# A change to a kernel

A Trainium2 kernel in raw Bass. Each change is traced through the code before it is run; then its result is given, and at the end why.

## The inputs

From the reference program:

~~~python
kernel_name = 'mk_gnn_preln_d2_gnn_r32_d6fd5d'
~~~

The reference program's inputs, by name, type and shape:

~~~text
x: float32 [256, 512]
src: int32 [4352]
dst: int32 [4352]
edge_attr_20: float32 [4352, 20]
edge_attr_4: float32 [4352, 4]
edge_weight: float32 [4352]
L0_gnn_weight: float32 [512, 512]
L0_gnn_bias: float32 [512]
L1_gnn_w_in2f_s: float32 [128, 32]
L1_gnn_w_in2f_v: float32 [128, 32]
L1_gnn_W1: float32 [20, 32]
L1_gnn_b1: float32 [32]
L1_gnn_W2: float32 [32, 192]
L1_gnn_b2: float32 [192]
L1_gnn_w_f2o1_s: float32 [64, 128]
L1_gnn_w_f2o1_v: float32 [64, 128]
L1_gnn_w_f2o2_s: float32 [128, 128]
L1_gnn_w_f2o2_v: float32 [128, 128]
~~~

## The kernel

This version passes the check below. Parts that the changes do not touch are left out, as marked.

~~~python
import concourse.bass as bass
from concourse import mybir
from contextlib import ExitStack
def gnn_preln_kernel(nc, x, idx, dst_row, f_t, yr, w0, bias0, w1, w2, b2, w_in, w_o1s, w_o1vt, w_o2s, w_o2v,
                     eye, iota, ident_iota, out):
    fp32 = mybir.dt.float32
    fp32r = mybir.dt.float32r
    bf16 = mybir.dt.bfloat16
    i32 = mybir.dt.int32
    ALU = mybir.AluOpType
    ACT = mybir.ActivationFunctionType
    P = 128
    N, D = x.shape
    NH = N // P
    KD = D // P
    T = dst_row.shape[1] // P
    E = T * P
    TG = 4
    NG = (T + TG - 1) // TG
    F = w1.shape[1] // TG
    B = w_in.shape[0]
    C = 4 * F
    S = 8
    KF = f_t.shape[0]
    RG = 3
    RW = 4
    RY = 6
    POOL_FILTERS = (0, 1, 3, 4)
    LATE = NG - 1
    WARM = 8
    WAVES = ((0, 2), (2, 6), (6, 12), (12, 20), (20, 28), (28, 32), (32, T))
    LN_EPS = 1e-5
    IS3 = 3.0 ** -0.5
    SB = B ** -0.5
    SF = (2 * F) ** -0.5
    def tiles(g):
        return min(TG, T - TG * g)
    ctx = ExitStack()
    with ctx:
        def sb(name, shape, dt=fp32):
            return ctx.enter_context(nc.sbuf_tensor(name, shape, dt))
        def sem(name):
            return ctx.enter_context(nc.semaphore(name))
# ... lines 44 to 46 left out
        f_sb = sb("f_sb", [KF, NG * P])
# ... lines 48 to 56 left out
        o1s_sb = sb("o1s_sb", [2 * F, B])
        o1vt_sb = sb("o1vt_sb", [B, P])
        o2s_sb = sb("o2s_sb", [B, B])
        o2v_sb = sb("o2v_sb", [B, B])
        id_iota = sb("id_iota", [P, P + NH])
        id_sb, iota_c = id_iota[:, 0:P], id_iota[:, P:P + NH]
        eye_sb = sb("eye_sb", [P, NH, N], bf16)
        idp = sb("idp", [P, 2 * T, 2], bf16)
        iota_r = sb("iota_r", [P, N], bf16)
        idb = sb("idb", [P, P], bf16)
        Os = sb("Os", [P, T, N], bf16)
        OdT = sb("OdT", [P, NH, E])
        Od = OdT[:, 0, :].bitcast(bf16).rearrange("p (t n) -> p t n", t=T)
        OsR = sb("OsR", [P, RG, TG, N], fp32r)
        st6 = sb("st6", [P, NH, 6])
        mv1 = sb("mv1", [P, NH, 2])
        h1 = sb("h1", [P, NH, D])
        h1T = sb("h1T", [P, NH, KD, P])
        xb = sb("xb", [P, NH, D])
        ve = sb("ve", [P, NH])
        neghalf = sb("neghalf", [P, 2 * NH])
        CI = sb("CI", [P, NH, N], bf16)
        A = sb("A", [P, NH, N], fp32r)
        deg = sb("deg", [P, 2 * NH])
        scales = sb("scales", [P, 2 * NH])
        dinv, s1 = scales[:, 0:NH], scales[:, NH:2 * NH]
        hW_hi = sb("hW_hi", [P, NH, D], fp32r)
# ... lines 84 to 86 left out
        sq = sb("sq", [P, NH])
        h2, h2T = h1, h1T
        ve2 = sb("ve2", [P, NH])
        s2 = sb("s2", [P, NH])
        H = sb("H", [P, NH, C])
        za = sb("za", [P, NG * P])
        hX = sb("hX", [P, NG * P], fp32r)
        hY = sb("hY", [P, NG * P], fp32r)
# ... lines 95 to 98 left out
        Wsb = w0_sb
        warmup = sb("warmup", [P, 512], bf16)
        WY = sb("WY", [P, RY, TG, S * F])
        late = dst_bc[:].bitcast(fp32)
        M = late[:, 0:RG * TG * S * F].rearrange("p (o b t n) -> p o b t n", o=RG, b=2, t=TG)
# ... lines 104 to 107 left out
        wc_sb = sb("wc_sb", [P, B])
# ... lines 109 to 112 left out
        bank = [ctx.enter_context(nc.psum_tensor(f"bank{i}", [P, 512], fp32)) for i in range(8)]
        bT = bank[2][:, :].bitcast(bf16)
        (d_x, d_idx, d_iota, d_dst, d_f, d_yr, d_w0, d_b0, d_w1, d_w2, d_b2, d_win, d_o1s, d_o1v, d_o2s, d_o2v, d_id,
         d_eye, d_out) = [sem("dma_" + n) for n in
                         "x idx iota dst f yr w0 b0 w1 w2 b2 win o1s o1v o2s o2v id eye out".split()]
        names = ("half warmup idp idb st mv1 ve h1 tp1 h1T hW "
                 "onehot adj CI CT A degve scales hW_hi hW_lo L0 xb x1 "
                 "h2 neg_h2 tp2 h2T sq ve2 s2 H Hs "
                 "z zabs zexp zln hT hhi hXlo hYlo w2hi w2lo ones b2r b2p W Wsb "
                 "y WYp WYd OdT OsR "
                 "G part prod MA MB MhA MhB MlA MlB MlA_late MlB_late scat "
                 "scatA aggA aggT wc wcs o1 os1 ta te tl rl os1T fin os2 ov o")
        q = {n: sem("s_" + n) for n in names.split()}
        def wave(t):
            return next(i for i, (t0, t1) in enumerate(WAVES) if t0 <= t < t1) + 1
        zb = (bank[2], bank[3], bank[7])
        gbank = (bank[0], bank[1], bank[7])
        fbank = [bank[i] for i in (3, 2, 0, 1, 3, 2, 3, 2, 3)]
        def weighted(g):
            own = [i for i in range(NG) if (i in POOL_FILTERS) == (g in POOL_FILTERS)]
            return q["WYp" if g in POOL_FILTERS else "WYd"], own.index(g) + 1
        def weight_filters(eng, wait_ge, g):
            t0, n = TG * g, tiles(g)
            w = Wsb[:, g % RW, 0:n * P].rearrange("p (t k f) -> p t k f", t=n, k=4)
            wy = WY[:, g % RY, 0:n, :].rearrange("p t (k f) -> p t k f", k=S)
            yv = y[:, t0:t0 + n, 1:4].unsqueeze(3).broadcast_to((P, n, 3, F))
            y0 = y[:, t0:t0 + n, 0:1].unsqueeze(3).broadcast_to((P, n, 2, F))
            wait_ge(q["Wsb"], g + 1)
            wait_ge(q["y"], 1)
            eng.tensor_tensor(wy[:, :, 0:8:4, :], w[:, :, 0:2, :], y0, ALU.mult)
            eng.tensor_tensor(wy[:, :, 1:4, :], w[:, :, 2:3, :].broadcast_to((P, n, 3, F)), yv, ALU.mult)
            eng.tensor_tensor(wy[:, :, 5:8, :], w[:, :, 3:4, :].broadcast_to((P, n, 3, F)), yv,
                              ALU.mult).then_inc(weighted(g)[0], 1)
        block = ctx.enter_context(nc.Block())
        @block.sync
        def _(sp):
            sp.dma_start(idx_sb[:], idx).then_inc(d_idx, 16)
            sp.dma_start(x_sb[:, :, :], x.rearrange("(a p) d -> p a d", p=P)).then_inc(d_x, 16)
            sp.dma_start(w0_sb[:, :, :], w0.rearrange("(k p) n -> p k n", p=P)).then_inc(d_w0, 16)
            sp.dma_start(b0_sb[:], bias0.broadcast_to((P, D))).then_inc(d_b0, 16)
            sp.dma_start(win_sb[:], w_in).then_inc(d_win, 16)
            sp.dma_start(o1s_sb[:], w_o1s).then_inc(d_o1s, 16)
            sp.dma_start(dst_bc[:], dst_row.broadcast_to((P, E))).then_inc(d_dst, 16)
            sp.dma_start(o1vt_sb[:], w_o1vt).then_inc(d_o1v, 16)
            sp.dma_start(o2s_sb[:], w_o2s).then_inc(d_o2s, 16)
            sp.dma_start(o2v_sb[:], w_o2v).then_inc(d_o2v, 16)
            for a in range(NH):
                sp.wait_ge(q["ov"], a + 1)
                sp.dma_start(out[a * P:(a + 1) * P, B:], o_sb[:, a, B:]).then_inc(d_out, 16)
            sp.wait_ge(d_out, 16 * (NH + 1))
        @block.scalar
        def _(act):
            act.dma_start(iota_r[:], iota).then_inc(d_iota, 16)
            act.dma_start(w1_sb[:], w1).then_inc(d_w1, 16)
            act.dma_start(f_sb[:], f_t).then_inc(d_f, 16)
            act.dma_start(id_iota[:], ident_iota).then_inc(d_id, 16)
            act.dma_start(w2_sb[:], w2).then_inc(d_w2, 16)
            act.dma_start(b2_sb[:], b2).then_inc(d_b2, 16)
            act.dma_start(yr_sb[:, :, :], yr).then_inc(d_yr, 16)
            act.dma_start(eye_sb[:, :, :], eye).then_inc(d_eye, 16)
            nc.scalar.preload_act_table_set("natural_log_exp_and_others")
            def absolute(c):
                lo, hi = 512 * c, min(512 * (c + 1), NG * P)
                act.wait_ge(q["z"], c + 1)
                nc.scalar.activation(za[:, lo:hi], zb[c][:, 0:hi - lo], ACT.Abs).then_inc(q["zabs"], 1)
            absolute(0)
            for a in range(NH):
                act.wait_ge(q["tp1"], a + 1)
                nc.scalar.activation(h1T[:, a, :, :], bank[(6, 1)[a]][:, :], ACT.Copy).then_inc(q["h1T"], 1)
            absolute(1)
            absolute(2)
            act.wait_ge(d_w2, 16)
            nc.scalar.activation(w2_hi[:], w2_sb[:], ACT.Copy).then_inc(q["w2hi"], 1)
            act.wait_ge(q["zabs"], 3)
            nc.scalar.activation(za[:], za[:], ACT.Exp, scale=-1.0).then_inc(q["zexp"], 1)
            act.wait_ge(q["zexp"], 1)
            act.wait_ge(q["half"], 1)
            nc.scalar.activation(za[:], za[:], ACT.Ln, bias=warm[:, 0:1], scale=0.5).then_inc(q["zln"], 1)
            act.wait_ge(q["hT"], 3)
            nc.scalar.activation(hX[0:64, :], za[0:64, :], ACT.Copy).then_inc(q["hhi"], 1)
            nc.scalar.activation(hY[64:128, :], za[64:128, :], ACT.Copy).then_inc(q["hhi"], 1)
            def scatter_onehots(g):
                t0, n = TG * g, tiles(g)
                act.wait_ge(q["onehot"], wave(t0 + n - 1))
                if g >= RG:
                    act.wait_ge(q["scat"], g - RG + 1)
                nc.scalar.activation(OsR[:, g % RG, 0:n, :], Os[:, t0:t0 + n, :], ACT.Copy).then_inc(q["OsR"], 1)
            scatter_onehots(0)
            scatter_onehots(1)
            def filters_out(g):
                act.wait_ge(q["W"], g + 1)
                if g == 0:
                    act.wait_ge(q["hW"], NH)
                if g >= RW:
                    act.wait_ge(*weighted(g - RW))
                n = tiles(g)
                nc.scalar.activation(Wsb[:, g % RW, 0:n * P], fbank[g][:, 0:n * P], ACT.Copy).then_inc(q["Wsb"], 1)
            act.wait_ge(q["scales"], 1)
            for a in range(NH):
                act.wait_ge(q["hW"], a + 1)
                nc.scalar.activation(hW_hi[:, a, :], bank[a][:, :], ACT.Copy, scale=s1[:, a:a + 1]).then_inc(q["hW_hi"], 1)
            act.wait_ge(q["x1"], 1)
            nc.scalar.activation(h2[:, 0, :], x1[:, 0, :], ACT.Identity, bias=xsum[:, 0:1],
                                 scale=-float(D)).then_inc(q["neg_h2"], 1)
            for a in range(NH):
                act.wait_ge(q[("neg_h2", "h2")[a]], 1)
                if a > 0:
                    act.wait_ge(q["sq"], a)
                nc.scalar.activation(za[:, 0:D], h2[:, a, :], ACT.Square, accum_out=sq[:, a:a + 1]).then_inc(q["sq"], 1)
            for g in range(4):
                filters_out(g)
            act.wait_ge(q["s2"], 1)
            for a in range(NH):
                act.wait_ge(q["H"], a + 1)
                nc.scalar.activation(H[:, a, :], bank[6 + a][:, 0:C], ACT.Copy, scale=s2[:, a:a + 1]).then_inc(q["Hs"], 1)
            filters_out(4)
            scatter_onehots(2)
            filters_out(5)
            for g in range(NG):
                n = tiles(g)
                o = g % RG
                act.wait_ge(q["MB"], g + 1)
                if g >= RG:
                    act.wait_ge(q["scat"], g - RG + 1)
                nc.scalar.activation(Mh[:, o, 1, 0:n, :], M[:, o, 1, 0:n, :], ACT.Copy).then_inc(q["MhB"], 1)
                act.wait_ge(q["MA"], g + 1)
                nc.scalar.activation(Mh[:, o, 0, 0:n, :], M[:, o, 0, 0:n, :], ACT.Copy).then_inc(q["MhA"], 1)
                if g == 1:
                    act.wait_ge(q["wc"], 1)
                    nc.scalar.activation(wc_sb[:], bank[6][:, 0:B], ACT.Copy, scale=SF * SB).then_inc(q["wcs"], 1)
                if RG <= g + 1 < NG:
                    scatter_onehots(g + 1)
                if g in (0, 1, 3):
                    filters_out({0: 6, 1: 7, 3: 8}[g])
            act.wait_ge(q["scat"], NG)
            nc.scalar.activation(aggT[:, 1, :], bank[5][:, 0:N], ACT.Copy).then_inc(q["aggT"], 1)
            act.wait_ge(q["os1"], 1)
            nc.scalar.activation(ta[:], bank[2][:, 0:N], ACT.Abs, scale=SF).then_inc(q["ta"], 1)
            act.wait_ge(q["ta"], 1)
            nc.scalar.activation(te[:], ta[:], ACT.Exp, scale=-1.0).then_inc(q["te"], 1)
            act.wait_ge(q["te"], 1)
            nc.scalar.activation(ta[:], te[:], ACT.Ln, bias=warm[:, 0:1], scale=0.5).then_inc(q["tl"], 1)
# ... lines 255 to 257 left out
        def _(pool):
            nc.gpsimd.memset(warm[:], 0.5).then_inc(q["half"], 1)
            nc.gpsimd.memset(neghalf[:], -0.5).then_inc(q["half"], 1)
            nc.gpsimd.memset(ones[:], 1.0).then_inc(q["ones"], 1)
            nc.gpsimd.memset(scratch[:], 4.0).then_inc(q["half"], 1)
            pool.wait_ge(q["half"], 3)
            nc.gpsimd.tensor_tensor(scratch[:], scratch[:], neghalf[:], ALU.pow).then_inc(q["half"], 1)
            pool.wait_ge(d_b2, 16)
            nc.gpsimd.tensor_copy(b2p[:], b2_sb[:]).then_inc(q["b2p"], 1)
            pool.wait_ge(q["b2p"], 1)
            nc.gpsimd.tensor_tensor(b2r[:], b2_sb[0:64, :], b2p[0:64, :], ALU.subtract).then_inc(q["b2r"], 1)
            pool.wait_ge(q["b2r"], 1)
            nc.gpsimd.tensor_copy(b2p[0:64, :], b2r[:]).then_inc(q["b2p"], 1)
            pool.wait_ge(q["b2p"], 2)
            nc.gpsimd.tensor_tensor(b2p[0:32, :], b2r[0:32, :], b2p[0:32, :], ALU.subtract).then_inc(q["b2p"], 1)
            pool.wait_ge(q["b2p"], 3)
            pool.wait_ge(q["degve"], 1)
            pool.wait_ge(q["half"], 2)
            nc.gpsimd.tensor_tensor(scales[:], deg[:], neghalf[:], ALU.pow).then_inc(q["scales"], 1)
            pool.wait_ge(d_b0, 16)
            pool.wait_ge(d_x, 16)
            nc.gpsimd.tensor_tensor(xb[:, :, :], x_sb[:, :, :], b0_sb[:].unsqueeze(1).broadcast_to((P, NH, D)),
                                    ALU.add).then_inc(q["xb"], 1)
            pool.wait_ge(d_yr, 16)
            nc.gpsimd.tensor_tensor(y[:, :, :], yr_sb[:, :, 0:4], yr_sb[:, :, 4:5].broadcast_to((P, T, 4)),
                                    ALU.mult).then_inc(q["y"], 1)
            weight_filters(nc.gpsimd, pool.wait_ge, 0)
            pool.wait_ge(q["sq"], NH)
            nc.gpsimd.tensor_scalar(ve2[:], sq[:], B / D, LN_EPS * D * D * B, ALU.mult, ALU.add).then_inc(q["ve2"], 1)
            pool.wait_ge(q["ve2"], 1)
            nc.gpsimd.tensor_tensor(s2[:], ve2[:], neghalf[:, 0:NH], ALU.pow).then_inc(q["s2"], 1)
            weight_filters(nc.gpsimd, pool.wait_ge, 1)
            weight_filters(nc.gpsimd, pool.wait_ge, 3)
            weight_filters(nc.gpsimd, pool.wait_ge, 4)
            for g in range(LATE):
                n = tiles(g)
                o = g % RG
                pool.wait_ge(q["MhB"], g + 1)
                if g >= RG:
                    pool.wait_ge(q["scat"], g - RG + 1)
                nc.gpsimd.tensor_tensor(Ml[:, o, 1, 0:n, :], M[:, o, 1, 0:n, :], Mh[:, o, 1, 0:n, :].bitcast(fp32),
                                        ALU.subtract).then_inc(q["MlB"], 1)
                if g < LATE - 1:
                    pool.wait_ge(q["MhA"], g + 1)
                    nc.gpsimd.tensor_tensor(Ml[:, o, 0, 0:n, :], M[:, o, 0, 0:n, :], Mh[:, o, 0, 0:n, :].bitcast(fp32),
                                            ALU.subtract).then_inc(q["MlA"], 1)
        @block.vector
        def _(dve):
            def onehots(w):
                t0, t1 = WAVES[w]
                n = t1 - t0
                nodes = iota_r[:].rearrange("p (h k) -> p h k", k=2).unsqueeze(1).broadcast_to((P, n, P, 2))
                for first, into in ((0, Os), (T, Od)):
                    of_edge = idp[:, first + t0:first + t1, :].unsqueeze(2).broadcast_to((P, n, P, 2))
                    last = nc.vector.tensor_tensor(into[:, t0:t1, :].rearrange("p t (h k) -> p t h k", k=2), nodes, of_edge,
                                                   ALU.is_equal)
                last.then_inc(q["onehot"], 1)
            nc.vector.memset(warmup[:], 0.0).then_inc(q["warmup"], 1)
            dve.wait_ge(d_idx, 16)
            nc.vector.tensor_copy(idp[:, :, :], idx_sb[:, :].unsqueeze(2).broadcast_to((P, 2 * T, 2))).then_inc(q["idp"], 1)
# ... lines 318 to 322 left out
            for a in range(NH):
                nc.vector.bn_stats(st6[:, a, :], x_sb[:, a, :]).then_inc(q["st"], 1)
                dve.wait_ge(q["st"], a + 1)
                nc.vector.bn_aggr(mv1[:, a, :], st6[:, a, :]).then_inc(q["mv1"], 1)
                dve.wait_ge(q["mv1"], a + 1)
                nc.vector.tensor_scalar(h1[:, a, :], x_sb[:, a, :], mv1[:, a, 0:1], 0.0, ALU.subtract,
                                        ALU.max).then_inc(q["h1"], 1)
            nc.vector.tensor_scalar(ve[:], mv1[:, :, 1], LN_EPS, None, ALU.add).then_inc(q["ve"], 1)
            onehots(2)
            onehots(3)
            dve.wait_ge(d_id, 16)
            nc.vector.tensor_copy(idb[:], id_sb).then_inc(q["idb"], 1)
            dve.wait_ge(q["w2hi"], 1)
            nc.vector.tensor_tensor(w2_lo[:], w2_sb[:], w2_hi[:].bitcast(fp32), ALU.subtract).then_inc(q["w2lo"], 1)
            dve.wait_ge(d_o1s, 16)
            nc.vector.tensor_scalar(o1s_sb[F:2 * F, :], o1s_sb[F:2 * F, :], IS3, None, ALU.mult).then_inc(q["o1"], 1)
            dve.wait_ge(q["zln"], 1)
            for c in range(3):
                lo, hi = 512 * c, min(512 * (c + 1), NG * P)
                nc.vector.scalar_tensor_tensor(za[:, lo:hi], zb[c][:, 0:hi - lo], 0.0, za[:, lo:hi],
                                               ALU.max, ALU.add).then_inc(q["hT"], 1)
            onehots(4)
            onehots(5)
            onehots(6)
            dve.wait_ge(q["adj"], 1)
            dve.wait_ge(d_eye, 16)
            for a in range(NH):
                nc.vector.scalar_tensor_tensor(CI[:, a, :], bank[4 + a][:, 0:N], 1.0, eye_sb[:, a, :], ALU.min,
                                               ALU.add).then_inc(q["CI"], 1)
            dve.wait_ge(q["CT"], 1)
            for a in range(NH):
# ... lines 354 to 359 left out
            def node_onehots(a, c):
                lo, hi = c * E // 2, (c + 1) * E // 2
                nc.vector.tensor_scalar(OdT[:, a, lo:hi], dst_bc[:, lo:hi], iota_c[:, a:a + 1], None,
                                        ALU.is_equal).then_inc(q["OdT"], 1)
            dve.wait_ge(q["hhi"], 2)
            nc.vector.tensor_tensor(hX[64:128, :], za[0:64, :], hX[0:64, :].bitcast(fp32), ALU.subtract).then_inc(q["hXlo"], 1)
            for a in range(NH):
                dve.wait_ge(q["hW_hi"], a + 1)
                nc.vector.scalar_tensor_tensor(hW_lo[:, a, :], bank[a][:, :], s1[:, a:a + 1],
                                               hW_hi[:, a, :].bitcast(fp32), ALU.mult, ALU.subtract).then_inc(q["hW_lo"], 1)
            nc.vector.tensor_tensor(hY[0:64, :], za[64:128, :], hY[64:128, :].bitcast(fp32), ALU.subtract).then_inc(q["hYlo"], 1)
            dve.wait_ge(d_dst, 16)
            node_onehots(0, 0)
            dve.wait_ge(q["xb"], 1)
            for a in range(NH):
                dve.wait_ge(q["L0"], a + 1)
                nc.vector.scalar_tensor_tensor(x1[:, a, :], bank[4 + a][:, :], dinv[:, a:a + 1], xb[:, a, :], ALU.mult,
                                               ALU.add, accum_out=xsum[:, a:a + 1]).then_inc(q["x1"], 1)
            dve.wait_ge(q["x1"], 2)
            nc.vector.tensor_scalar(h2[:, 1, :], x1[:, 1, :], float(D), xsum[:, 1:2], ALU.mult,
                                    ALU.subtract).then_inc(q["h2"], 1)
            for a in range(NH):
                dve.wait_ge(q["tp2"], a + 1)
                nc.vector.tensor_scalar(h2T[:, a, :, :], bank[6 + a][:, :].rearrange("p (k n) -> p k n", k=KD),
                                        (-1.0, 1.0)[a], 0.0, ALU.mult, ALU.max).then_inc(q["h2T"], 1)
            node_onehots(1, 0)
            node_onehots(0, 1)
            node_onehots(1, 1)
            weight_filters(nc.vector, dve.wait_ge, 2)
            for g in range(NG):
                n, o = tiles(g), g % RG
                G = gbank[o][:, 0:n * C].rearrange("p (t c f) -> p t c f", t=n, c=4)
# ... lines 392 to 405 left out
                nc.vector.tensor_tensor(mA[:, :, 0:4:2, :], sn.broadcast_to((P, n, 2, F)), wy[:, :, 0:2, :], ALU.mult)
                nc.vector.tensor_tensor(mA[:, :, 3, :], G[:, :, 1, :], wy[:, :, 4, :], ALU.mult).then_inc(q["prod"], 1)
                dve.wait_ge(q["part"], g + 1)
                nc.vector.tensor_reduce(mA[:, :, 1, :], tc.rearrange("p t c f -> p t f c"), mybir.AxisListType.X,
                                        ALU.add).then_inc(q["MA"], 1)
                if 1 <= g <= 4:
                    weight_filters(nc.vector, dve.wait_ge, g + 4)
            for g, b, rounded, left in ((LATE - 1, 0, "MhA", "MlA_late"), (LATE, 0, "MhA", "MlA_late"),
                                        (LATE, 1, "MhB", "MlB_late")):
                o, n = g % RG, tiles(g)
# ... lines 416 to 438 left out
        def _(pe):
# ... lines 440 to 442 left out
            def adjacency(ts):
                for t in ts:
                    pe.wait_ge(q["onehot"], wave(t))
                    for a in range(NH):
                        last = nc.tensor.matmul(bank[4 + a][:, 0:N], Os[:, t, a * P:(a + 1) * P], Od[:, t, :],
                                                start=(t == 0), stop=(t == T - 1))
                if t == T - 1:
                    last.then_inc(q["adj"], 1)
            adjacency(range(0, 2))
            pe.wait_ge(d_f, 16)
            pe.wait_ge(d_w1, 16)
            def hidden(c):
                lo, hi = 512 * c, min(512 * (c + 1), NG * P)
                nc.tensor.matmul(zb[c][:, 0:hi - lo], w1_sb[:], f_sb[:, lo:hi], start=True, stop=True).then_inc(q["z"], 1)
            hidden(0)
            adjacency(range(2, 6))
            hidden(1)
            pe.wait_ge(d_id, 16)
            for a in range(NH):
                pe.wait_ge(q["h1"], a + 1)
                for k in range(KD):
                    last = nc.tensor.transpose(bank[(6, 1)[a]][:, k * P:(k + 1) * P], h1[:, a, k * P:(k + 1) * P], id_sb)
                last.then_inc(q["tp1"], 1)
                if a == 0:
                    adjacency(range(6, 9))
            hidden(2)
            pe.wait_ge(d_w0, 16)
            def first_layer(a, k0, k1):
                pe.wait_ge(q["h1T"], a + 1)
                for k in range(k0, k1):
                    last = nc.tensor.matmul(bank[a][:, :], h1T[:, a, k, :], w0_sb[:, k, :], start=(k == 0), stop=(k == KD - 1))
                if k1 == KD:
                    last.then_inc(q["hW"], 1)
            def filters(g):
                n = tiles(g)
                if g == 0:
                    pe.wait_ge(q["hXlo"], 1)
                    pe.wait_ge(q["hYlo"], 1)
                    pe.wait_ge(q["w2lo"], 1)
                    pe.wait_ge(q["b2p"], 3)
                    pe.wait_ge(q["ones"], 1)
                if g == 1:
                    pe.wait_ge(q["A"], NH)
                before = [i for i in range(g) if fbank[i] is fbank[g]]
                if before:
                    pe.wait_ge(q["Wsb"], before[-1] + 1)
                ps = fbank[g][:, 0:n * P]
                nc.tensor.matmul(ps, ones[:], b2p[:].unsqueeze(1).broadcast_to((96, n, P)), start=True, stop=False)
                for i, stack in enumerate((hX, hY)[0:n // 2]):
                    for part in (w2_hi, w2_lo):
                        last = nc.tensor.matmul(ps[:, 2 * P * i:2 * P * (i + 1)], stack[:, g * P:(g + 1) * P], part[:],
                                                start=False, stop=(2 * i + 2 == n and part is w2_lo))
                last.then_inc(q["W"], 1)
            adjacency(range(9, 12))
            first_layer(0, 0, KD)
            adjacency(range(12, T))
            first_layer(1, 0, 1)
            pe.wait_ge(q["idb"], 1)
            pe.wait_ge(q["CI"], NH)
            for a in range(NH):
                for b in range(NH):
                    last = nc.tensor.transpose(bT[:, a * N + b * P:a * N + (b + 1) * P], CI[:, b, a * P:(a + 1) * P], idb[:])
            last.then_inc(q["CT"], 1)
            first_layer(1, 1, KD)
            for p, (part, ready) in enumerate(((hW_hi, "hW_hi"), (hW_lo, "hW_lo"))):
                for b in range(NH):
                    pe.wait_ge(q[ready], b + 1)
                    for a in range(NH):
                        last = nc.tensor.matmul(bank[4 + a][:, :], A[:, b, a * P:(a + 1) * P], part[:, b, :],
                                                start=(b == 0 and p == 0), stop=(b == NH - 1 and p == 1))
                        if b == NH - 1 and p == 1:
                            last.then_inc(q["L0"], 1)
            filters(0)
            filters(1)
            filters(2)
            def transposes(a):
                pe.wait_ge(q[("neg_h2", "h2")[a]], 1)
                for k in range(4):
                    src = h2[:, a, 0:B] if k == 0 else h2[:, a, B:].rearrange("p (b c) -> p c b", c=3)[:, k - 1, :]
                    last = nc.tensor.transpose(bank[6 + a][:, k * P:(k + 1) * P], src, id_sb)
                last.then_inc(q["tp2"], 1)
            def node_channels(a):
                pe.wait_ge(q["h2T"], a + 1)
                for k in range(4):
                    w = win_sb[:, 0:F] if k == 0 else win_sb[:, F:2 * F]
                    last = nc.tensor.matmul(bank[6 + a][:, k * F:(k + 1) * F], h2T[:, a, k, :], w, start=True, stop=True)
                last.then_inc(q["H"], 1)
            transposes(0)
            transposes(1)
            filters(3)
            pe.wait_ge(d_win, 16)
            node_channels(0)
            node_channels(1)
            filters(4)
            filters(5)
            def gather(g):
                if g == 0:
                    pe.wait_ge(q["OdT"], NH)
                    pe.wait_ge(q["Hs"], NH)
                if (TG * g + tiles(g)) * P > E // 2:
                    pe.wait_ge(q["OdT"], 2 * NH)
                if gbank[g % RG] in fbank:
                    pe.wait_ge(q["Wsb"], max(i for i in range(NG) if fbank[i] is gbank[g % RG]) + 1)
                if g >= RG:
                    pe.wait_ge(q["prod"], g - RG + 1)
                for j in range(tiles(g)):
                    t = TG * g + j
                    for a in range(NH):
                        last = nc.tensor.matmul(gbank[g % RG][:, j * C:(j + 1) * C], OdT[:, a, t * P:(t + 1) * P], H[:, a, :],
                                                start=(a == 0), stop=(a == NH - 1))
                last.then_inc(q["G"], 1)
            def scatter(g):
                pe.wait_ge(q["OsR"], g + 1)
                for b in (1, 0) if g < LATE else (0, 1):
                    if g == LATE:
                        pe.wait_ge(q[("MlA_late", "MlB_late")[b]], 2 - b)
                    elif (g, b) == (LATE - 1, 0):
                        pe.wait_ge(q["MlA_late"], 1)
                    else:
                        pe.wait_ge(q[("MlA", "MlB")[b]], g + 1)
                    for j in range(tiles(g)):
                        t = TG * g + j
                        for part in (Mh, Ml):
                            last = nc.tensor.matmul(bank[4 + b][:, 0:N], part[:, g % RG, b, j, :], OsR[:, g % RG, j, :],
                                                    start=(t == 0 and part is Mh), stop=(t == T - 1 and part is Ml))
                    if g == LATE and b == 0:
                        last.then_inc(q["scatA"], 1)
                last.then_inc(q["scat"], 1)
            LAG = 2
            for g in range(NG + LAG):
                if g < NG:
                    gather(g)
                    if g in (0, 1, 3):
                        filters({0: 6, 1: 7, 3: 8}[g])
                if g == LAG:
                    pe.wait_ge(d_o1v, 16)
                    pe.wait_ge(d_o2v, 16)
                    nc.tensor.matmul(bank[6][:, 0:B], o1vt_sb[:], o2v_sb[:], start=True, stop=True).then_inc(q["wc"], 1)
                if g >= LAG:
                    scatter(g - LAG)
            pe.wait_ge(q["aggA"], 1)
            pe.wait_ge(q["o1"], 1)
            nc.tensor.matmul(bank[2][:, 0:N], o1s_sb[:], aggT[0:64, 0, :], start=True, stop=True).then_inc(q["os1"], 1)
            pe.wait_ge(q["aggT"], 1)
            pe.wait_ge(q["wcs"], 1)
# ... lines 588 to 598 left out
def kernel(x, src, dst, edge_attr_20, edge_attr_4, edge_weight, L0_gnn_weight, L0_gnn_bias, L1_gnn_w_in2f_s,
# ... lines 600 to 606 left out
    P, TG = 128, 4
    E, R = g["edge_attr_20"].shape
    F = g["L1_gnn_W1"].shape[1]
    T = E // P
    NG = -(-T // TG)
    N = g["x"].shape[0]
    def edges_on_partitions(a):
        return np.ascontiguousarray(np.moveaxis(a.reshape(T, P, *a.shape[1:]), 0, 1))
# ... lines 615 to 631 left out
    eye = np.zeros((P, N // P, N), bf)
# ... lines 633 to 657 left out
    args = [nc.dram_tensor(k, v.shape, mybir.dt.from_np(v.dtype), kind="ExternalInput").ap() for k, v in arrays.items()]
    out = nc.dram_tensor("out", g["x"].shape, mybir.dt.float32, kind="ExternalOutput").ap()
# ... lines 660 to 663 left out
~~~

## The check

Each version is built for the chip and then run in the instruction-level simulator with its race detector on. The run must end, and the outputs must be finite and agree with the reference within bounds. A version can fail by a data race, a semaphore race, a deadlock, NaN or inf, wrong values, a read of memory that it has not written, or a refusal by the build. The simulator fills memory that was never written with NaN and refuses most reads of bytes that still belong to an earlier tile.

## Change 1, to the kernel above

~~~diff
--- before.py
+++ after.py
@@ -23,9 +23,8 @@
     S = 8
     KF = f_t.shape[0]
     RG = 3
-    RW = 4
     RY = 6
-    POOL_FILTERS = (0, 1, 3, 4)
+    EARLY = 2
     LATE = NG - 1
     WARM = 8
     WAVES = ((0, 2), (2, 6), (6, 12), (12, 20), (20, 28), (28, 32), (32, T))
@@ -63,7 +62,6 @@
         eye_sb = sb("eye_sb", [P, NH, N], bf16)
         idp = sb("idp", [P, 2 * T, 2], bf16)
         iota_r = sb("iota_r", [P, N], bf16)
-        idb = sb("idb", [P, P], bf16)
         Os = sb("Os", [P, T, N], bf16)
         OdT = sb("OdT", [P, NH, E])
         Od = OdT[:, 0, :].bitcast(bf16).rearrange("p (t n) -> p t n", t=T)
@@ -115,11 +113,11 @@
         (d_x, d_idx, d_iota, d_dst, d_f, d_yr, d_w0, d_b0, d_w1, d_w2, d_b2, d_win, d_o1s, d_o1v, d_o2s, d_o2v, d_id,
          d_eye, d_out) = [sem("dma_" + n) for n in
                          "x idx iota dst f yr w0 b0 w1 w2 b2 win o1s o1v o2s o2v id eye out".split()]
-        names = ("half warmup idp idb st mv1 ve h1 tp1 h1T hW "
+        names = ("half warmup idp st mv1 ve h1 tp1 h1T hW "
                  "onehot adj CI CT A degve scales hW_hi hW_lo L0 xb x1 "
-                 "h2 neg_h2 tp2 h2T sq ve2 s2 H Hs "
+                 "h2 neg_h2 tp2 h2T0 h2T sq ve2 s2 H Hs "
                  "z zabs zexp zln hT hhi hXlo hYlo w2hi w2lo ones b2r b2p W Wsb "
-                 "y WYp WYd OdT OsR "
+                 "y WY0 WY OdT OsR "
                  "G part prod MA MB MhA MhB MlA MlB MlA_late MlB_late scat "
                  "scatA aggA aggT wc wcs o1 os1 ta te tl rl os1T fin os2 ov o")
         q = {n: sem("s_" + n) for n in names.split()}
@@ -127,17 +125,21 @@
             return next(i for i, (t0, t1) in enumerate(WAVES) if t0 <= t < t1) + 1
         zb = (bank[2], bank[3], bank[7])
         gbank = (bank[0], bank[1], bank[7])
-        fbank = [bank[i] for i in (3, 2, 0, 1, 3, 2, 3, 2, 3)]
+        fbank = [bank[(3, 2, 6)[g % 3]] for g in range(NG)]
         def weighted(g):
-            own = [i for i in range(NG) if (i in POOL_FILTERS) == (g in POOL_FILTERS)]
-            return q["WYp" if g in POOL_FILTERS else "WYd"], own.index(g) + 1
+            return (q["WY0"], g + 1) if g < EARLY else (q["WY"], g - EARLY + 1)
         def weight_filters(eng, wait_ge, g):
-            t0, n = TG * g, tiles(g)
-            w = Wsb[:, g % RW, 0:n * P].rearrange("p (t k f) -> p t k f", t=n, k=4)
+            n = tiles(g)
+            if g < EARLY:
+                wait_ge(q["Wsb"], g + 1)
+                w = Wsb[:, g, 0:n * P].rearrange("p (t k f) -> p t k f", t=n, k=4)
+            else:
+                wait_ge(q["W"], g + 1)
+                w = fbank[g][:, 0:n * P].rearrange("p (t k f) -> p t k f", t=n, k=4)
+            t0 = TG * g
             wy = WY[:, g % RY, 0:n, :].rearrange("p t (k f) -> p t k f", k=S)
             yv = y[:, t0:t0 + n, 1:4].unsqueeze(3).broadcast_to((P, n, 3, F))
             y0 = y[:, t0:t0 + n, 0:1].unsqueeze(3).broadcast_to((P, n, 2, F))
-            wait_ge(q["Wsb"], g + 1)
             wait_ge(q["y"], 1)
             eng.tensor_tensor(wy[:, :, 0:8:4, :], w[:, :, 0:2, :], y0, ALU.mult)
             eng.tensor_tensor(wy[:, :, 1:4, :], w[:, :, 2:3, :].broadcast_to((P, n, 3, F)), yv, ALU.mult)
@@ -149,6 +151,7 @@
             sp.dma_start(idx_sb[:], idx).then_inc(d_idx, 16)
             sp.dma_start(x_sb[:, :, :], x.rearrange("(a p) d -> p a d", p=P)).then_inc(d_x, 16)
             sp.dma_start(w0_sb[:, :, :], w0.rearrange("(k p) n -> p k n", p=P)).then_inc(d_w0, 16)
+            sp.dma_start(eye_sb[:, :, :], eye).then_inc(d_eye, 16)
             sp.dma_start(b0_sb[:], bias0.broadcast_to((P, D))).then_inc(d_b0, 16)
             sp.dma_start(win_sb[:], w_in).then_inc(d_win, 16)
             sp.dma_start(o1s_sb[:], w_o1s).then_inc(d_o1s, 16)
@@ -163,24 +166,23 @@
         @block.scalar
         def _(act):
             act.dma_start(iota_r[:], iota).then_inc(d_iota, 16)
+            act.dma_start(f_sb[:], f_t).then_inc(d_f, 16)
             act.dma_start(w1_sb[:], w1).then_inc(d_w1, 16)
-            act.dma_start(f_sb[:], f_t).then_inc(d_f, 16)
             act.dma_start(id_iota[:], ident_iota).then_inc(d_id, 16)
             act.dma_start(w2_sb[:], w2).then_inc(d_w2, 16)
+            nc.scalar.preload_act_table_set("natural_log_exp_and_others")
             act.dma_start(b2_sb[:], b2).then_inc(d_b2, 16)
             act.dma_start(yr_sb[:, :, :], yr).then_inc(d_yr, 16)
-            act.dma_start(eye_sb[:, :, :], eye).then_inc(d_eye, 16)
-            nc.scalar.preload_act_table_set("natural_log_exp_and_others")
             def absolute(c):
                 lo, hi = 512 * c, min(512 * (c + 1), NG * P)
                 act.wait_ge(q["z"], c + 1)
                 nc.scalar.activation(za[:, lo:hi], zb[c][:, 0:hi - lo], ACT.Abs).then_inc(q["zabs"], 1)
             absolute(0)
+            absolute(1)
+            absolute(2)
             for a in range(NH):
                 act.wait_ge(q["tp1"], a + 1)
                 nc.scalar.activation(h1T[:, a, :, :], bank[(6, 1)[a]][:, :], ACT.Copy).then_inc(q["h1T"], 1)
-            absolute(1)
-            absolute(2)
             act.wait_ge(d_w2, 16)
             nc.scalar.activation(w2_hi[:], w2_sb[:], ACT.Copy).then_inc(q["w2hi"], 1)
             act.wait_ge(q["zabs"], 3)
@@ -197,20 +199,14 @@
                 if g >= RG:
                     act.wait_ge(q["scat"], g - RG + 1)
                 nc.scalar.activation(OsR[:, g % RG, 0:n, :], Os[:, t0:t0 + n, :], ACT.Copy).then_inc(q["OsR"], 1)
+            act.wait_ge(q["scales"], 1)
+            for a in range(NH):
+                act.wait_ge(q["hW"], a + 1)
+                nc.scalar.activation(hW_hi[:, a, :], bank[a][:, :], ACT.Copy, scale=s1[:, a:a + 1]).then_inc(q["hW_hi"], 1)
             scatter_onehots(0)
             scatter_onehots(1)
-            def filters_out(g):
-                act.wait_ge(q["W"], g + 1)
-                if g == 0:
-                    act.wait_ge(q["hW"], NH)
-                if g >= RW:
-                    act.wait_ge(*weighted(g - RW))
-                n = tiles(g)
-                nc.scalar.activation(Wsb[:, g % RW, 0:n * P], fbank[g][:, 0:n * P], ACT.Copy).then_inc(q["Wsb"], 1)
-            act.wait_ge(q["scales"], 1)
-            for a in range(NH):
-                act.wait_ge(q["hW"], a + 1)
-                nc.scalar.activation(hW_hi[:, a, :], bank[a][:, :], ACT.Copy, scale=s1[:, a:a + 1]).then_inc(q["hW_hi"], 1)
+            act.wait_ge(q["wc"], 1)
+            nc.scalar.activation(wc_sb[:], bank[6][:, 0:B], ACT.Copy, scale=SF * SB).then_inc(q["wcs"], 1)
             act.wait_ge(q["x1"], 1)
             nc.scalar.activation(h2[:, 0, :], x1[:, 0, :], ACT.Identity, bias=xsum[:, 0:1],
                                  scale=-float(D)).then_inc(q["neg_h2"], 1)
@@ -219,15 +215,18 @@
                 if a > 0:
                     act.wait_ge(q["sq"], a)
                 nc.scalar.activation(za[:, 0:D], h2[:, a, :], ACT.Square, accum_out=sq[:, a:a + 1]).then_inc(q["sq"], 1)
-            for g in range(4):
-                filters_out(g)
+                if a == 0:
+                    act.wait_ge(q["tp2"], 1)
+                    nc.scalar.activation(h2T[:, 0, :, :], bank[6][:, :], ACT.Relu, scale=-1.0).then_inc(q["h2T0"], 1)
+            for g in range(EARLY):
+                act.wait_ge(q["W"], g + 1)
+                nc.scalar.activation(Wsb[:, g, :], fbank[g][:, :], ACT.Copy).then_inc(q["Wsb"], 1)
             act.wait_ge(q["s2"], 1)
             for a in range(NH):
                 act.wait_ge(q["H"], a + 1)
-                nc.scalar.activation(H[:, a, :], bank[6 + a][:, 0:C], ACT.Copy, scale=s2[:, a:a + 1]).then_inc(q["Hs"], 1)
-            filters_out(4)
+                nc.scalar.activation(H[:, a, :], bank[4 + a][:, 0:C], ACT.Copy,
+                                     scale=s2[:, a:a + 1]).then_inc(q["Hs"], 1)
             scatter_onehots(2)
-            filters_out(5)
             for g in range(NG):
                 n = tiles(g)
                 o = g % RG
@@ -237,13 +236,8 @@
                 nc.scalar.activation(Mh[:, o, 1, 0:n, :], M[:, o, 1, 0:n, :], ACT.Copy).then_inc(q["MhB"], 1)
                 act.wait_ge(q["MA"], g + 1)
                 nc.scalar.activation(Mh[:, o, 0, 0:n, :], M[:, o, 0, 0:n, :], ACT.Copy).then_inc(q["MhA"], 1)
-                if g == 1:
-                    act.wait_ge(q["wc"], 1)
-                    nc.scalar.activation(wc_sb[:], bank[6][:, 0:B], ACT.Copy, scale=SF * SB).then_inc(q["wcs"], 1)
                 if RG <= g + 1 < NG:
                     scatter_onehots(g + 1)
-                if g in (0, 1, 3):
-                    filters_out({0: 6, 1: 7, 3: 8}[g])
             act.wait_ge(q["scat"], NG)
             nc.scalar.activation(aggT[:, 1, :], bank[5][:, 0:N], ACT.Copy).then_inc(q["aggT"], 1)
             act.wait_ge(q["os1"], 1)
@@ -262,6 +256,10 @@
             nc.gpsimd.memset(scratch[:], 4.0).then_inc(q["half"], 1)
             pool.wait_ge(q["half"], 3)
             nc.gpsimd.tensor_tensor(scratch[:], scratch[:], neghalf[:], ALU.pow).then_inc(q["half"], 1)
+            pool.wait_ge(q["half"], 4)
+            pool.wait_ge(d_o1s, 16)
+            nc.gpsimd.tensor_scalar(o1s_sb[F:2 * F, :], o1s_sb[F:2 * F, :], IS3, 0.0, ALU.mult, ALU.add).then_inc(q["o1"], 1)
+            pool.wait_ge(q["o1"], 1)
             pool.wait_ge(d_b2, 16)
             nc.gpsimd.tensor_copy(b2p[:], b2_sb[:]).then_inc(q["b2p"], 1)
             pool.wait_ge(q["b2p"], 1)
@@ -281,14 +279,12 @@
             pool.wait_ge(d_yr, 16)
             nc.gpsimd.tensor_tensor(y[:, :, :], yr_sb[:, :, 0:4], yr_sb[:, :, 4:5].broadcast_to((P, T, 4)),
                                     ALU.mult).then_inc(q["y"], 1)
-            weight_filters(nc.gpsimd, pool.wait_ge, 0)
             pool.wait_ge(q["sq"], NH)
             nc.gpsimd.tensor_scalar(ve2[:], sq[:], B / D, LN_EPS * D * D * B, ALU.mult, ALU.add).then_inc(q["ve2"], 1)
             pool.wait_ge(q["ve2"], 1)
             nc.gpsimd.tensor_tensor(s2[:], ve2[:], neghalf[:, 0:NH], ALU.pow).then_inc(q["s2"], 1)
-            weight_filters(nc.gpsimd, pool.wait_ge, 1)
-            weight_filters(nc.gpsimd, pool.wait_ge, 3)
-            weight_filters(nc.gpsimd, pool.wait_ge, 4)
+            for g in range(EARLY):
+                weight_filters(nc.gpsimd, pool.wait_ge, g)
             for g in range(LATE):
                 n = tiles(g)
                 o = g % RG
@@ -328,22 +324,15 @@
                 nc.vector.tensor_scalar(h1[:, a, :], x_sb[:, a, :], mv1[:, a, 0:1], 0.0, ALU.subtract,
                                         ALU.max).then_inc(q["h1"], 1)
             nc.vector.tensor_scalar(ve[:], mv1[:, :, 1], LN_EPS, None, ALU.add).then_inc(q["ve"], 1)
-            onehots(2)
-            onehots(3)
-            dve.wait_ge(d_id, 16)
-            nc.vector.tensor_copy(idb[:], id_sb).then_inc(q["idb"], 1)
+            for w in range(2, len(WAVES)):
+                onehots(w)
             dve.wait_ge(q["w2hi"], 1)
             nc.vector.tensor_tensor(w2_lo[:], w2_sb[:], w2_hi[:].bitcast(fp32), ALU.subtract).then_inc(q["w2lo"], 1)
-            dve.wait_ge(d_o1s, 16)
-            nc.vector.tensor_scalar(o1s_sb[F:2 * F, :], o1s_sb[F:2 * F, :], IS3, None, ALU.mult).then_inc(q["o1"], 1)
             dve.wait_ge(q["zln"], 1)
             for c in range(3):
                 lo, hi = 512 * c, min(512 * (c + 1), NG * P)
                 nc.vector.scalar_tensor_tensor(za[:, lo:hi], zb[c][:, 0:hi - lo], 0.0, za[:, lo:hi],
                                                ALU.max, ALU.add).then_inc(q["hT"], 1)
-            onehots(4)
-            onehots(5)
-            onehots(6)
             dve.wait_ge(q["adj"], 1)
             dve.wait_ge(d_eye, 16)
             for a in range(NH):
@@ -363,13 +352,14 @@
                                         ALU.is_equal).then_inc(q["OdT"], 1)
             dve.wait_ge(q["hhi"], 2)
             nc.vector.tensor_tensor(hX[64:128, :], za[0:64, :], hX[0:64, :].bitcast(fp32), ALU.subtract).then_inc(q["hXlo"], 1)
+            nc.vector.tensor_tensor(hY[0:64, :], za[64:128, :], hY[64:128, :].bitcast(fp32), ALU.subtract).then_inc(q["hYlo"], 1)
             for a in range(NH):
                 dve.wait_ge(q["hW_hi"], a + 1)
                 nc.vector.scalar_tensor_tensor(hW_lo[:, a, :], bank[a][:, :], s1[:, a:a + 1],
                                                hW_hi[:, a, :].bitcast(fp32), ALU.mult, ALU.subtract).then_inc(q["hW_lo"], 1)
-            nc.vector.tensor_tensor(hY[0:64, :], za[64:128, :], hY[64:128, :].bitcast(fp32), ALU.subtract).then_inc(q["hYlo"], 1)
             dve.wait_ge(d_dst, 16)
             node_onehots(0, 0)
+            node_onehots(1, 0)
             dve.wait_ge(q["xb"], 1)
             for a in range(NH):
                 dve.wait_ge(q["L0"], a + 1)
@@ -378,14 +368,12 @@
             dve.wait_ge(q["x1"], 2)
             nc.vector.tensor_scalar(h2[:, 1, :], x1[:, 1, :], float(D), xsum[:, 1:2], ALU.mult,
                                     ALU.subtract).then_inc(q["h2"], 1)
-            for a in range(NH):
-                dve.wait_ge(q["tp2"], a + 1)
-                nc.vector.tensor_scalar(h2T[:, a, :, :], bank[6 + a][:, :].rearrange("p (k n) -> p k n", k=KD),
-                                        (-1.0, 1.0)[a], 0.0, ALU.mult, ALU.max).then_inc(q["h2T"], 1)
-            node_onehots(1, 0)
+            dve.wait_ge(q["tp2"], 2)
+            nc.vector.tensor_scalar(h2T[:, 1, :, :], bank[7][:, :].rearrange("p (k n) -> p k n", k=KD), 0.0, None,
+                                    ALU.max).then_inc(q["h2T"], 1)
             node_onehots(0, 1)
             node_onehots(1, 1)
-            weight_filters(nc.vector, dve.wait_ge, 2)
+            weight_filters(nc.vector, dve.wait_ge, EARLY)
             for g in range(NG):
                 n, o = tiles(g), g % RG
                 G = gbank[o][:, 0:n * C].rearrange("p (t c f) -> p t c f", t=n, c=4)
@@ -408,8 +396,8 @@
                 dve.wait_ge(q["part"], g + 1)
                 nc.vector.tensor_reduce(mA[:, :, 1, :], tc.rearrange("p t c f -> p t f c"), mybir.AxisListType.X,
                                         ALU.add).then_inc(q["MA"], 1)
-                if 1 <= g <= 4:
-                    weight_filters(nc.vector, dve.wait_ge, g + 4)
+                if EARLY + 1 + g < NG:
+                    weight_filters(nc.vector, dve.wait_ge, EARLY + 1 + g)
             for g, b, rounded, left in ((LATE - 1, 0, "MhA", "MlA_late"), (LATE, 0, "MhA", "MlA_late"),
                                         (LATE, 1, "MhB", "MlB_late")):
                 o, n = g % RG, tiles(g)
@@ -454,18 +442,16 @@
             def hidden(c):
                 lo, hi = 512 * c, min(512 * (c + 1), NG * P)
                 nc.tensor.matmul(zb[c][:, 0:hi - lo], w1_sb[:], f_sb[:, lo:hi], start=True, stop=True).then_inc(q["z"], 1)
-            hidden(0)
             adjacency(range(2, 6))
-            hidden(1)
+            for c in range(3):
+                hidden(c)
             pe.wait_ge(d_id, 16)
             for a in range(NH):
                 pe.wait_ge(q["h1"], a + 1)
                 for k in range(KD):
                     last = nc.tensor.transpose(bank[(6, 1)[a]][:, k * P:(k + 1) * P], h1[:, a, k * P:(k + 1) * P], id_sb)
                 last.then_inc(q["tp1"], 1)
-                if a == 0:
-                    adjacency(range(6, 9))
-            hidden(2)
+            adjacency(range(6, 12))
             pe.wait_ge(d_w0, 16)
             def first_layer(a, k0, k1):
                 pe.wait_ge(q["h1T"], a + 1)
@@ -483,9 +469,12 @@
                     pe.wait_ge(q["ones"], 1)
                 if g == 1:
                     pe.wait_ge(q["A"], NH)
-                before = [i for i in range(g) if fbank[i] is fbank[g]]
-                if before:
-                    pe.wait_ge(q["Wsb"], before[-1] + 1)
+                if g == 2:
+                    pe.wait_ge(q["h2T0"], 1)
+                if 3 <= g < 3 + EARLY:
+                    pe.wait_ge(q["Wsb"], g - 2)
+                elif g >= 3 + EARLY:
+                    pe.wait_ge(*weighted(g - 3))
                 ps = fbank[g][:, 0:n * P]
                 nc.tensor.matmul(ps, ones[:], b2p[:].unsqueeze(1).broadcast_to((96, n, P)), start=True, stop=False)
                 for i, stack in enumerate((hX, hY)[0:n // 2]):
@@ -493,17 +482,15 @@
                         last = nc.tensor.matmul(ps[:, 2 * P * i:2 * P * (i + 1)], stack[:, g * P:(g + 1) * P], part[:],
                                                 start=False, stop=(2 * i + 2 == n and part is w2_lo))
                 last.then_inc(q["W"], 1)
-            adjacency(range(9, 12))
-            first_layer(0, 0, KD)
+            first_layer(0, 0, 2)
             adjacency(range(12, T))
-            first_layer(1, 0, 1)
-            pe.wait_ge(q["idb"], 1)
+            first_layer(0, 2, KD)
             pe.wait_ge(q["CI"], NH)
             for a in range(NH):
                 for b in range(NH):
-                    last = nc.tensor.transpose(bT[:, a * N + b * P:a * N + (b + 1) * P], CI[:, b, a * P:(a + 1) * P], idb[:])
+                    last = nc.tensor.transpose(bT[:, a * N + b * P:a * N + (b + 1) * P], CI[:, b, a * P:(a + 1) * P], eye_sb[:, 0, 0:P])
             last.then_inc(q["CT"], 1)
-            first_layer(1, 1, KD)
+            first_layer(1, 0, KD)
             for p, (part, ready) in enumerate(((hW_hi, "hW_hi"), (hW_lo, "hW_lo"))):
                 for b in range(NH):
                     pe.wait_ge(q[ready], b + 1)
@@ -512,37 +499,39 @@
                                                 start=(b == 0 and p == 0), stop=(b == NH - 1 and p == 1))
                         if b == NH - 1 and p == 1:
                             last.then_inc(q["L0"], 1)
+            pe.wait_ge(d_o1v, 16)
+            pe.wait_ge(d_o2v, 16)
+            nc.tensor.matmul(bank[6][:, 0:B], o1vt_sb[:], o2v_sb[:], start=True, stop=True).then_inc(q["wc"], 1)
             filters(0)
             filters(1)
-            filters(2)
             def transposes(a):
                 pe.wait_ge(q[("neg_h2", "h2")[a]], 1)
+                if a == 0:
+                    pe.wait_ge(q["wcs"], 1)
                 for k in range(4):
                     src = h2[:, a, 0:B] if k == 0 else h2[:, a, B:].rearrange("p (b c) -> p c b", c=3)[:, k - 1, :]
                     last = nc.tensor.transpose(bank[6 + a][:, k * P:(k + 1) * P], src, id_sb)
                 last.then_inc(q["tp2"], 1)
             def node_channels(a):
-                pe.wait_ge(q["h2T"], a + 1)
+                pe.wait_ge(q[("h2T0", "h2T")[a]], 1)
                 for k in range(4):
                     w = win_sb[:, 0:F] if k == 0 else win_sb[:, F:2 * F]
-                    last = nc.tensor.matmul(bank[6 + a][:, k * F:(k + 1) * F], h2T[:, a, k, :], w, start=True, stop=True)
+                    last = nc.tensor.matmul(bank[4 + a][:, k * F:(k + 1) * F], h2T[:, a, k, :], w, start=True, stop=True)
                 last.then_inc(q["H"], 1)
             transposes(0)
             transposes(1)
-            filters(3)
             pe.wait_ge(d_win, 16)
             node_channels(0)
+            filters(2)
             node_channels(1)
+            filters(3)
             filters(4)
-            filters(5)
             def gather(g):
                 if g == 0:
                     pe.wait_ge(q["OdT"], NH)
                     pe.wait_ge(q["Hs"], NH)
                 if (TG * g + tiles(g)) * P > E // 2:
                     pe.wait_ge(q["OdT"], 2 * NH)
-                if gbank[g % RG] in fbank:
-                    pe.wait_ge(q["Wsb"], max(i for i in range(NG) if fbank[i] is gbank[g % RG]) + 1)
                 if g >= RG:
                     pe.wait_ge(q["prod"], g - RG + 1)
                 for j in range(tiles(g)):
@@ -572,12 +561,8 @@
             for g in range(NG + LAG):
                 if g < NG:
                     gather(g)
-                    if g in (0, 1, 3):
-                        filters({0: 6, 1: 7, 3: 8}[g])
-                if g == LAG:
-                    pe.wait_ge(d_o1v, 16)
-                    pe.wait_ge(d_o2v, 16)
-                    nc.tensor.matmul(bank[6][:, 0:B], o1vt_sb[:], o2v_sb[:], start=True, stop=True).then_inc(q["wc"], 1)
+                    if 5 <= g + 4 < NG and g >= 1:
+                        filters(g + 4)
                 if g >= LAG:
                     scatter(g - LAG)
             pe.wait_ge(q["aggA"], 1)
~~~

### Trace

1. Hunks in order.
- Constants: `RW` and `POOL_FILTERS` go; `EARLY = 2`.
- `idb` buffer removed.
- Semaphores: `idb`, `WYp`, `WYd` out; `h2T0`, `WY0`, `WY` in.
- `fbank` becomes banks 3,2,6 repeating; `weight_filters` reads `Wsb` for g<2 and PSUM otherwise.
- The `eye_sb` DMA moves to SP; ACT's DMAs are reordered.
- ACT: `absolute` calls first; `hW_hi` before `OsR`; early `wc_sb` copy; Relu into `h2T[:, 0]`; two `Wsb` copies; `H` from banks 4/5.
- Pool: scales `o1s_sb`; weights groups 0, 1.
- DVE: all one-hots early; `d_id` and `d_o1s` waits removed; `hYlo` and `node_onehots(1, 0)` earlier; `h2T[:, 1]` only; weights groups 2..8.
- PE: `hidden`, `adjacency`, `first_layer` reordered; `eye_sb` as identity; early `wc`; `node_channels` into banks 4/5; new `filters` waits and places.

2. Sizes. The old `fbank` has 9 entries, so NG = 9. `bank[a][:, :]` holds D = 512 columns; `NH` = 2. A gather writes TG·C = 16F columns of a 512-column bank, so F ≤ 32. New `fbank`: g0..g8 = 3,2,6,3,2,6,3,2,6. SBUF only shrinks.

3. Front of the kernel: is there a cycle? PE needs waves 1–2, `d_f`, `d_w1`, `d_id`, `h1`, then wave 3. DVE issues every `onehots(w)` before its `w2hi` wait. ACT runs `absolute(0..2)` (z 1..3), `h1T` (tp1 1, 2), then `w2hi`. PE reaches `adj` with `d_w0`, `h1T` 1 and waves 4–7. DVE then does `hT`, waits `adj`, gives `CI`. `first_layer(1, 0, KD)` waits `h1T` 2 before it overwrites bank 1. `first_layer(0, ...)` is split round matmuls into banks 4/5, which leave bank 0's bits alone. Every wait has an upstream producer.

4. Removed `dve.wait_ge(d_id, 16)`: DVE still reads `iota_c` in `node_onehots`. Is it covered? PE executes `pe.wait_ge(d_id, 16)` before the matmul that increments `adj`, and `dve.wait_ge(q["adj"], 1)` precedes the first `node_onehots`. That chain orders the DMA before the read.

5. `eye_sb[:, 0, 0:P]` as identity: bf16 like `CI`, 128×128, SBUF. PE has no `d_eye` wait, but `dve.wait_ge(d_eye, 16)` precedes the `CI` increments and PE waits `CI` ≥ 2. The fill of `eye` lies in lines left out; the printed lines show its shape (P, N//P, N) and its addition to the clipped adjacency, block `a` for bank 4+a.

6. `o1s_sb` on Pool: SBUF, partitions F:2F, after `pool.wait_ge(d_o1s, 16)`. It is scaled once, and the `os1` matmul still waits `o1` ≥ 1. `half` reaches 4 through three memsets and the pow, so the new wait is met.

7. Bank 6 in sequence. `h1` transposes write; ACT copies (`h1T` 1, waited in `first_layer(0, ...)`). `wc` writes; ACT reads after `wc` 1; `transposes(0)` waits `wcs` 1. ACT's Relu reads after `tp2` 1; `filters(2)` waits `h2T0`. DVE reads g2 after `W` 3; `filters(5)` waits `weighted(2)` = `WY` 1; `filters(8)` waits `weighted(5)` = `WY` 4. A cycle through `wcs`? `wc` follows the `L0` matmuls, which need `hW_hi`; ACT gives that before `act.wait_ge(q["wc"], 1)`. Each handover has its semaphore.

8. Banks 3 and 2. `filters(0)` waits `hXlo` ← `hhi` 2 ← `hT` 3, after the last read of `zb[1]`. `filters(1)` waits `A` 2 for `bT`. `filters(3)` waits `Wsb` 1, `filters(4)` `Wsb` 2: the ACT copies out of banks 3 and 2. `filters(6)` waits `WY` 2 (g3, bank 3), `filters(7)` `WY` 3 (g4, bank 2). The increment sits on the third `tensor_tensor`; the Trainium skill, "PSUM — Partial Sum Buffer", gives VectorE's queue as strict FIFO and an engine-attached increment as firing on completion. The `os1` write to bank 2 comes after `scatter(8)` waits `MlA_late`, which DVE issues after `weight_filters(7)` and `(8)`.

9. Operand legality. On DVE `w` is the only PSUM input, `y0` and `yv` are SBUF; the same page allows one PSUM tensor input. Pool runs only g = 0, 1, the `Wsb` branch, so it never touches PSUM. For g = 8 `filters` writes and DVE reads the same `0:n * P`. The Trainium skill, "ScalarE: Activation LUTs", puts relu in every table set. Relu with scale −1 equals the old multiply by −1 and max with 0; for a = 1 the max alone equals the old factor 1.0.

10. `Wsb` = `w0_sb`: the removed `filters_out` carried `hW` ≥ 2. ACT already waits `hW` 2 in the `hW_hi` loop, before `Wsb[:, 0, :]` is written. Slots 0, 1 are written once, so the `weighted(g - RW)` wait has nothing left to guard.

11. Banks 4/5 for `node_channels`: is the DVE `x1` read over? a = 0: `h2T0` ← `tp2` 1 ← `neg_h2` ← `x1` 1. a = 1: `h2T` 1 follows `dve.wait_ge(q["x1"], 2)`. ACT reads after `H` a+1; `gather(0)` waits `Hs` 2 before any `scatter` writes these banks. `h2T` aliases `h1T`; its writes follow `tp2`, which comes after PE's `first_layer` reads.

12. Removed `Wsb` wait in `gather`: `gbank` = 0,1,7 no longer shares a bank with `fbank`. Banks 0/1 were last read for `hW_lo`, waited by PE; bank 7 for `h2T`, waited in `node_channels(1)`. `OdT` increments keep the order (0,0),(1,0),(0,1),(1,1), so 2 still means both first halves.

13. Middle cycle check. ACT: `sq` 1, `h2T0`, `sq` 2, `Wsb` 1–2 (W 1–2 already given), `s2`. Pool gives `s2` from `sq` 2 before it waits `Wsb`. PE's `filters(3)` blocks on `Wsb` 1 only after `H` 2. ACT's Square into `za` follows `x1` 1, which DVE issues after both `hXlo` and `hYlo`.

14. Main loop. PE: gather0, gather1, filters5 (`WY` 1, given before DVE's loop), gather2, filters6 (`WY` 2, after DVE group 0), scatter0, gather3 (`prod` 1), filters7 (`WY` 3, after group 1), scatter1, gather4, filters8 (`WY` 4, after group 2, needs `W` 6 from filters5). DVE after group g weights g+3: group 3 → g6 needs `W` 7; group 5 → g8 needs `W` 9, given at PE trip 4. `5 <= g + 4 < 9` covers 5..8, so `W` ends at 9 and `WY` at 7. `WY` slots 0,1,2 are rewritten after groups 3,4,5, three groups past their readers. DVE's wait on the weights is in lines left out; the diff leaves them untouched, and `weighted` keeps its signature.

15. Weighing. No printed line shows an unordered access, a cycle, an illegal operand or a changed value. The riskiest new access is PE's rewrite of a filter bank that DVE reads directly, closed by `pe.wait_ge(*weighted(g - 3))`; next is bank 6's chain, closed by `wcs` and `h2T0`. The remaining doubt lies with the unseen fill of `eye` and the unseen tail. The version is expected to pass.

Verdict before the run: it passes the check (chance of passing: 80 in 100).

### Result

The version passed the check.

## Why change 1 passed

A near version failed with a data race:

~~~text
PsumBankConflict: PSUM bank conflict (core 0): Activation READ(bank4) and the earlier PE WRITE(bank4) both use PSUM bank 4, partitions 0-31, and nothing orders them: the earlier instruction is PE instruction #139 and engine Activation is only synchronized with PE instructions through #130.
Prior Instruction I-699 :  PE Matmult out=[dt.float32@bank4_set+224:[[512, 128], [1, 32]]] in=[dt.float32@win_sb_set+32:[[64, 128], [1, 32]], dt.float32@h1T_set+896:[[1024, 128], [1, 128]]] start_tensor_calc=True stop_tensor_calc=True tile_size=(128, 128) tile_position=(0, 0)  update:S[s_H]++1
[cut]
~~~

From that version to this one:

~~~diff
--- before.py
+++ after.py
@@ -225,5 +225,5 @@
             for a in range(NH):
                 act.wait_ge(q["H"], a + 1)
-                nc.scalar.activation(H[:, a, :], bank[4][:, a * C:(a + 1) * C], ACT.Copy,
+                nc.scalar.activation(H[:, a, :], bank[4 + a][:, 0:C], ACT.Copy,
                                      scale=s2[:, a:a + 1]).then_inc(q["Hs"], 1)
             scatter_onehots(2)
@@ -517,5 +517,5 @@
                 for k in range(4):
                     w = win_sb[:, 0:F] if k == 0 else win_sb[:, F:2 * F]
-                    last = nc.tensor.matmul(bank[4][:, a * C + k * F:a * C + (k + 1) * F], h2T[:, a, k, :], w, start=True, stop=True)
+                    last = nc.tensor.matmul(bank[4 + a][:, k * F:(k + 1) * F], h2T[:, a, k, :], w, start=True, stop=True)
                 last.then_inc(q["H"], 1)
             transposes(0)
~~~

The most fragile place was the move of `node_channels` out of banks 6/7. ACT copies block `a` after `act.wait_ge(q["H"], a + 1)`, so its read for a = 0 is ordered only after the four matmuls of `node_channels(0)`. PE meanwhile goes on to `node_channels(1)`, which waits only on `h2T`, not on `Hs`.

In the near version both blocks went into `bank[4]`, at columns `a * C + k * F`. The message's prior instruction writes 32 columns at `bank4_set+224`: with F = 32 and C = 128 that is 128 + 3·32, so a = 1, k = 3, the matmul that increments `s_H`. The message does not print the ACT read. It is likely the a = 0 copy, which had seen only `H` 1. The columns were disjoint, but the rule goes by bank and 32-partition quadrant. The Trainium skill, "PSUM — Partial Sum Buffer", states that two engines on one bank and quadrant collide whatever the address, and the message agrees.

The passing version writes `bank[4 + a][:, k * F:(k + 1) * F]` and reads `bank[4 + a][:, 0:C]`. The a = 1 matmuls land in bank 5 while ACT reads bank 4. The next write to either bank, in `scatter`, follows `gather(0)`'s wait for `Hs` 2. A run on the chip: not run.

The trace in hindsight. Step 11 decided it: it tied each ACT read to `H` a+1, each write to the end of DVE's `x1` read, and the later `scatter` writes to `Hs` 2. It did not say outright that `node_channels(1)` runs unordered with ACT's a = 0 copy and is safe only through the separate bank. Step 15 ranked the filter banks as riskier. Step 5 rested on the left-out fill of `eye`, step 8 on left-out lines behind `A`, and step 14 on DVE's unseen wait for the weights. The pass settles these and the unseen tail for the simulator only.

To carry over. When matmul outputs are moved to other PSUM banks and another engine copies them out block by block, check that every other write to the same bank and quadrant, not only to the copy's own columns, is either covered by the copy's wait or itself waits for the copy. If one is not, add such a wait or give each block its own bank.
